# A change to a kernel

A Trainium2 kernel in raw Bass. Each change is traced through the code before it is run; then its result is given, and at the end why.

## The inputs

From the reference program:

~~~python
kernel_name = 'mk_audio_tower_d1_tok_audfeat256_r4_e3303e'
~~~

The reference program's inputs, by name, type and shape:

~~~text
x: float32 [32, 1, 10240]
L0_tok_conv0_w: float32 [128, 1, 10]
L0_tok_conv0_b: float32 [128]
L0_tok_conv1_w: float32 [128, 128, 8]
L0_tok_conv1_b: float32 [128]
L0_tok_conv2_w: float32 [128, 128, 4]
L0_tok_conv2_b: float32 [128]
L0_tok_conv3_w: float32 [128, 128, 4]
L0_tok_conv3_b: float32 [128]
L0_tok_n0_w: float32 [128]
L0_tok_n0_b: float32 [128]
L0_tok_n1_w: float32 [128]
L0_tok_n1_b: float32 [128]
L0_tok_n2_w: float32 [128]
L0_tok_n2_b: float32 [128]
L0_tok_n3_w: float32 [128]
L0_tok_n3_b: float32 [128]
L0_tok_n4_w: float32 [128]
L0_tok_n4_b: float32 [128]
L0_tok_mlp_w1: float32 [128, 512]
L0_tok_mlp_b1: float32 [512]
L0_tok_mlp_w2: float32 [512, 512]
L0_tok_mlp_b2: float32 [512]
L0_tok_mlp_w3: float32 [512, 1]
L0_tok_mlp_b3: float32 [1]
L0_attn_W_qkv: float32 [64, 192]
L0_attn_b_qkv: float32 [192]
L0_attn_W_out: float32 [64, 64]
L0_attn_b_out: float32 [64]
L0_ffn_route_id: int32 [64]
L0_ffn_Wi: float32 [128, 64]
L0_ffn_bi: float32 [128]
L0_ffn_Wr: float32 [2, 16, 128, 128]
L0_ffn_br: float32 [2, 16, 128]
L0_ffn_Ws: float32 [2, 1, 128, 128]
L0_ffn_bs: float32 [2, 1, 128]
L0_ffn_Wo: float32 [64, 128]
L0_ffn_bo: float32 [64]
~~~

## The kernel

This version passes the check below. Parts that the changes do not touch are left out, as marked.

~~~python
from contextlib import ExitStack
import numpy as np
import concourse.bass as bass
from concourse import mybir
F32 = mybir.dt.float32
F32R = mybir.dt.float32r
I32 = mybir.dt.int32
ALU = mybir.AluOpType
ACT = mybir.ActivationFunctionType
AX = mybir.AxisListType.X
B, L = 32, 10240
C = 128
# ... lines 13 to 15 left out
PH = 8
NW = T0 // PH
TAPS0, STRIDE0, PAD0 = 10, 5, 3
KX = TAPS0 * PH
KQ = KX + PH
K0 = KQ + 1
N = 2 * NW
W1P = T1 // 2 + 2
W2P = T2 + 2
DM = 512
MC = DM // C
TN = T3 // 2
D = 64
TOPK = T3 // 2
RG = 2
NR = GB * RG
TOK = 64
E = 16
# ... lines 34 to 36 left out
RAMP = 640
PHASE = RAMP + TN + 1
SAME = PHASE + PH
HALF = SAME + KQ
ROWNO = HALF + 32
NCONST = ROWNO + 1
CEN = TAPS0 + 4
GAIN, OFFS = CEN, CEN + 5
MB1, MB2, MW3 = CEN + 10, CEN + 14, CEN + 18
BS, BI, B3 = CEN + 22, CEN + 24, CEN + 25
NVEC = CEN + 26
def at(group, per, k):
    i, off = group
    c = off * per + k
    return c if i is None else i * per + c
def build(nc, a):
    with ExitStack() as ctx:
        def sb(name, shape, dt=F32):
            return ctx.enter_context(nc.sbuf_tensor(name, shape, dt))
        def ps(name):
            return ctx.enter_context(nc.psum_tensor(name, [128, 512], F32))
        def sem(name):
            return ctx.enter_context(nc.semaphore(name))
        cst = sb("cst", [128, NCONST])
        vec = sb("vec", [128, NVEC])
        cen = sb("cen", [128, CEN])
# ... lines 63 to 70 stand in the diff
        wch, wcl = sb("wch", [128, 16, 128], F32R), sb("wcl", [128, 16, 128], F32R)
        m1h, m1l = sb("m1h", [128, DM], F32R), sb("m1l", [128, DM], F32R)
        m2h, m2l = sb("m2h", [128, MC, DM], F32R), sb("m2l", [128, MC, DM], F32R)
        wqkvt = sb("wqkvt", [D, 3, D + 1])
        wqk = sb("wqk", [D + 1, D + 1])
        wvo = sb("wvo", [D + 1, D])
        wout = sb("wout", [D, D])
        bout = sb("bout", [128, D])
        wi = sb("wi", [D, 128])
        ws = sb("ws", [128, 2, 128])
        brt = sb("brt", [E, 2, 128])
        brh, brl = sb("brh", [E, 2, 128], F32R), sb("brl", [E, 2, 128], F32R)
        wo = sb("wo", [128, D])
        bo = sb("bo", [128, D])
        route_i = sb("route_i", [E, B * RG], I32)
        route_f = sb("route_f", [E, B * RG])
        route_c = sb("route_c", [1, B * RG])
        route_in = sb("route_in", [1, B * RG])
        pick = sb("pick", [1, B * RG], I32)
        onehot = sb("onehot", [E, B * RG], F32R)
        xt = [sb(f"xt{k}", [KQ, N]) for k in range(2)]
        quad = sb("quad", [KQ, N])
        eps0, rstd0, newt = (sb(x, [128, 32]) for x in ("eps0", "rstd0", "newt"))
        rst0w = sb("rst0w", [128, 4, KQ])
        xs = sb("xs", [K0, N])
        xh, xl = sb("xh", [K0, N], F32R), sb("xl", [K0, N], F32R)
        h0 = sb("h0", [128, 2, PH, 2, NW + 2], F32R)
# ... lines 98 to 110 left out
        g1 = [sb(f"g1_{m}", [128, 512]) for m in range(2)]
# ... lines 112 to 125 left out
        lv = sb("lv", [128, GB])
        lr = sb("lr", [128, GB])
        lx = sb("lx", [128, GB, D])
        lxt = sb("lxt", [D + 1, 512])
# ... lines 130 to 142 left out
        hc = sb("hc", [128, GB, D])
        l2x = sb("l2x", [128, GB, D])
        l2t = lxt[0:D, :]
        ub = sb("ub", [128, 3, 512])
# ... lines 147 to 163 stand in the diff
        s_xs, s_xh, s_xl = sem("x_scaled"), sem("x_high"), sem("x_low")
        s_c0, s_h0h, s_h0l, s_pad0 = sem("conv0"), sem("h0_high"), sem("h0_low"), sem("h0_pads")
        s_c1, s_c2, s_c3 = sem("conv1"), sem("conv2"), sem("conv3")
        s_conv = {1: s_c1, 2: s_c2, 3: s_c3}
        s_pad1, s_pad2 = sem("h1_pads"), sem("h2_pads")
        ns = {n: {x: sem(f"n{n}_{x}") for x in ("y", "sq", "var", "eps", "rstd", "rb", "z", "act", "hi", "lo")}
              for n in KINDS}
        PER = {1: 4, 2: 2, 3: 1, 4: 1}
        s_ft, s_fsum, s_fmean, s_ftc = sem("fT"), sem("f_sum"), sem("f_mean"), sem("fT_centred")
        s_m1, s_g1, s_g1h, s_g1l = sem("mlp1"), sem("gelu1"), sem("gelu1_high"), sem("gelu1_low")
        s_m2, s_g2, s_g2sum, s_m3, s_exp3, s_sig = sem("mlp2"), sem("gelu2"), sem("gelu2_summed"), sem("mlp3"), sem("exp3"), sem("sigmoid")
        s_tot, s_impn, s_cum, s_over, s_wm = sem("total"), sem("imp_normed"), sem("cumsum"), sem("over"), sem("wmat_product")
        s_wmat, s_pool, s_hb = sem("wmat"), sem("pooled"), sem("h_plus_bout")
        s_ln, s_lr, s_lx, s_lxp, s_lxt = (sem(x) for x in ("ln_stats", "ln_rstd", "ln_x", "ln_xT_product", "ln_xT"))
        s_qkvp, s_q, s_v, s_sp, s_s = (sem(x) for x in ("qkv_product", "queries", "v", "score_product", "scores"))
        s_top, s_sm, s_e, s_etp, s_et = (sem(x) for x in ("topk", "masked", "exp", "expT_product", "expT"))
        s_op, s_ha = sem("attn_product"), sem("attn_added")
# ... lines 181 to 196 stand in the diff
        def nxt(group):
# ... lines 198 to 211 stand in the diff
                    sp.wait_ge(s_xs, at(group, 2, k + 1 - 2))
                n = off * 2 + k if i is None else i * 2 + (off * 2 + k)
                src = a["x"][n, :, :] if i is None else a["x"][bass.ds(n, 1), :, :].rearrange("a r n -> (a r) n")
                sp.dma_start(xt[k][0:KX, :], src).then_inc(s_x[k], 16)
            def load_experts(group):
                i, off = group
                for n in range(NR):
                    c = off * NR + n if i is None else i * NR + (off * NR + n)
                    src = pick[0:1, c:c + 1] if i is None else pick[0:1, bass.ds(c, 1)]
                    x = sp.value_load(src, min_val=0, max_val=E)
                    sp.dma_start(wr[:, n, :, :], a["wr"][bass.ds(x, 1), :, :, :].rearrange("e p l o -> (e p) l o"))\
                      .then_inc(s_wr, 16)
            def store(group):
                i, off = group
                sp.wait_ge(s_res, at(group, 1, 1))
                src = res[:, :, :]
                n = off * GB if i is None else i * GB + off * GB
                o = a["out"][bass.ds(n, GB), :, :] if i is not None else a["out"][n:n + GB, :, :]
# ... lines 230 to 236 stand in the diff
                    load_x(nxt(gf), 1)
                if gd:
                    store(gd)
                if gc:
# ... lines 241 to 246 stand in the diff
            body(None, (None, NG - 1), (None, NG - 2), (None, NG - 3))
            body(None, None, (None, NG - 1), (None, NG - 2))
            body(None, None, None, (None, NG - 1))
            sp.wait_ge(s_x[1], 16 * (NG + 1))
            sp.wait_ge(s_out, 16 * NG)
        @block.tensor
# ... lines 253 to 266 stand in the diff
                    pe.wait_ge(s_xs, at(group, 2, k))
                mm(pF[0:KQ, :], gram[:, :], xt[k][:, :]).then_inc(s_quad, 1)
            def var0(group, k):
                pe.wait_ge(s_quadx, at(group, 2, k + 1))
                for b in range(4):
                    m = mm(pF[:, PH * b:PH * b + PH], quad[:, 128 * b:128 * b + 128],
                           cst[0:KQ, PHASE:PHASE + PH])
                m.then_inc(s_var0, 1)
            def spread0(group, k):
                pe.wait_ge(s_rst0w, at(group, 2, k + 1))
                for b in range(4):
                    m = mm(pF[0:KQ, 128 * b:128 * b + 128], rst0w[:, b, :], ident)
                m.then_inc(s_rb0, 1)
            def split3(out, wh, wl, xhi, xlo, first=True, last=True):
                mm(out, wh, xhi, first, False)
                mm(out, wh, xlo, False, False)
                return mm(out, wl, xhi, False, last)
            def conv0(group, k, js, before):
# ... lines 285 to 287 left out
                for j in js:
                    if j >= 3:
                        pe.wait_ge(s_h0l, at(group, 2 * PH, PH * k + j - 2))
                    elif before and before[j]:
                        n, value = before[j]
# ... lines 293 to 298 stand in the diff
                for t in taps:
                    p = 4 * r - 2 + t
                    o = 1 + p // PH
                    m = split3(pC[r][:, :], wch[:, t, :], wcl[:, t, :], h0[:, 0, p % PH, :, o:o + NW],
                               h0[:, 1, p % PH, :, o:o + NW], t == 0, t == 7)
# ... lines 304 to 309 stand in the diff
                    pe.wait_ge(s_h0l, at(front[0], 2 * PH, PH * front[1] + 6))
                for t in range(4):
                    r, o = (t + 1) % 2, (0 if t == 0 else 2 if t == 3 else 1)
                    m = split3(pC[2][:, :], wch[:, 8 + t, :], wcl[:, 8 + t, :], h1[:, 0, r, :, o:o + T2],
                               h1[:, 1, r, :, o:o + T2], t == 0, t == 3)
                m.then_inc(s_c2, 1)
            def var(n, group, idx, buf=0, blocks=4):
                pe.wait_ge(ns[n]["sq"], at(group, PER[n], idx))
                for b in range(blocks):
                    m = mm(var_bank[n][buf][:, b:b + 1], sq[n][buf][:, 128 * b:128 * b + 128], cst[:, ONES:ONES + 1])
                m.then_inc(ns[n]["var"], 1)
            def spread(n, group, idx, bank, blocks=4):
                pe.wait_ge(ns[n]["rstd"], at(group, PER[n], idx))
                for b in range(blocks):
                    m = mm(bank[:, 128 * b:128 * b + 128], rstd[n][:, b:b + 1].to_broadcast([128, 128]), ident)
                m.then_inc(ns[n]["rb"], 1)
            def conv3(group, gc):
                pe.wait_ge(ns[2]["lo"], at(group, 2, 2))
# ... lines 328 to 330 left out
                for t in range(4):
                    m = split3(pM[0][:, :], wch[:, 12 + t, :], wcl[:, 12 + t, :], h2[:, 0, :, t:t + 2 * T3 - 1:2],
                               h2[:, 1, :, t:t + 2 * T3 - 1:2], t == 0, t == 3)
                m.then_inc(s_c3, 1)
            def f_transposes(group):
                pe.wait_ge(ns[3]["act"], at(group, 1, 1))
                for b in range(GB):
                    m = nc.tensor.transpose(pM[1][:, 128 * b:128 * b + 128], f[:, 128 * b:128 * b + 128], ident)
                m.then_inc(s_ft, 1)
            def mlp1(group, ms):
                pe.wait_ge(ns[3]["lo"], at(group, 1, 1))
                for m_ in ms:
# ... lines 343 to 347 left out
                    split3(pM[m_ % 2][:, :], m1h[:, w], m1l[:, w], fh[:, :], fl[:, :]).then_inc(s_m1, 1)
# ... lines 349 to 364 left out
            def total(group):
                pe.wait_ge(s_sig, at(group, 1, 1))
                mm(pM[1][:, 0:GB], cst[:, ONES:ONES + 128], imp[:, :]).then_inc(s_tot, 1)
            def cumsum(group):
                pe.wait_ge(s_impn, at(group, 1, 1))
                mm(pM[1][:, 0:GB], cst[:, TRI:TRI + 128], impn[:, :]).then_inc(s_cum, 1)
            def shares(group):
                pe.wait_ge(s_over, at(group, 1, 1))
                mm(pM[0][:, 0:GB * TN], cst[:, SHIFT:SHIFT + 128], diff[:, :, :]).then_inc(s_wm, 1)
# ... lines 374 to 383 left out
            def qkv(group, gd):
# ... lines 385 to 387 left out
                mm(pT[1][0:D + 1, :], wqk[:, :], lxt[:, :]).then_inc(s_qkvp, 1)
# ... lines 389 to 402 left out
            def attend(group):
                pe.wait_ge(s_et, at(group, 1, 1))
                for b in range(GB):
                    m = mm(pT[0][:, D * b:D * b + D], eT[:, b, :], v[:, b, :])
                m.then_inc(s_op, 1)
            def x2_transposes(group):
                wait_apart(pe, s_lx, at(group, 2, 2))
                for b in range(GB):
                    m = nc.tensor.transpose(pT[1][0:D, 128 * b:128 * b + 128], l2x[:, b, :], ident)
                m.then_inc(s_lxp, 1)
            def ffn_in(group):
                pe.wait_ge(s_lxt, at(group, 2, 2))
                mm(pT[0][:, :], wi[:, :], l2t[:, :]).then_inc(s_fp, 1)
            def ffn_layer(group, l):
# ... lines 417 to 420 left out
                p = pT[1 - l]
                mm(p[:, :], ws[:, l, :], u[l][:, :], True, False)
                hot = onehot[:, off * NR:off * NR + NR] if i is None else onehot[:, bass.ds(i * NR + off * NR, NR)]
                for n in range(NR):
                    w = slice(TOK * n, TOK * n + TOK)
                    nc.tensor.matmul(p[:, w], wr[:, n, l, :], u[l][:, w], start=False, stop=False,
                                     skip_group_check=True)
                hot = hot.unsqueeze(2).to_broadcast([E, NR, TOK])
                nc.tensor.matmul(p[:, :], brl[:, l, :], hot, start=False, stop=False)
                nc.tensor.matmul(p[:, :], brh[:, l, :], hot, start=False, stop=True).then_inc(s_fp, 1)
            def ffn_out(group):
                pe.wait_ge(s_u, at(group, 3, 3))
                for b in range(GB):
                    m = mm(pT[1][:, D * b:D * b + D], u[2][:, 128 * b:128 * b + 128], wo[:, :])
                m.then_inc(s_fp, 1)
            def body(gf, gb, gc, gd):
                ng = gf and nxt(gf)
                before = gb and ((1, at(gb, 4, 3)), (1, at(gb, 4, 4)), (2, at(gb, 2, 1)))
# ... lines 439 to 444 stand in the diff
                if gd: e_transposes(gd)
                if gf: conv0(gf, 0, (6, 7), None)
                if gf: var0(gf, 1)
# ... lines 448 to 457 left out
                if gb: spread(2, gb, 2, pC[2])
# ... lines 459 to 464 left out
                if gf: spread(1, gf, 1, pC[0])
# ... lines 466 to 469 left out
                if gf: spread(1, gf, 2, pC[1])
# ... lines 471 to 493 left out
                if gf: spread(2, gf, 1, pC[2])
                if gf: var(1, gf, 3, 0)
                if gb: mlp2(gb, (1,))
                if gf: conv1(gf, 1, 1, range(4, 8))
                if gb: mlp2(gb, (2,))
                if gf: spread(1, gf, 3, pC[0])
# ... lines 500 to 510 stand in the diff
                body((i, 3), (i, 2), (i, 1), (i, 0))
            body(None, (None, NG - 1), (None, NG - 2), (None, NG - 3))
            body(None, None, (None, NG - 1), (None, NG - 2))
            body(None, None, None, (None, NG - 1))
        @block.scalar
        def _(sc):
            def do(out, in_, func, **k):
                return nc.scalar.activation(out, in_, func, **k)
            def x_high(group, k):
                sc.wait_ge(s_xs, at(group, 2, k + 1))
                do(xh[0:KQ, :], xs[0:KQ, :], ACT.Copy).then_inc(s_xh, 1)
            def relu0(group, k, js):
                for j in js:
                    sc.wait_ge(s_c0, at(group, 2 * PH, PH * k + j + 1))
                    do(h0[:, 0, j, :, 1:1 + NW], pC[j % 3][:, :].rearrange("p (b w) -> p b w", b=2), ACT.Relu)\
                        .then_inc(s_h0h, 1)
            def squares(n, group, idx, src, buf=0, cols=512):
                sc.wait_ge(s_pool if n == 4 else s_conv[n], at(group, PER[n], idx))
                nb = len(y[n])
                if n < 3 and not (group[0] is None and group[1] * PER[n] + idx <= nb):
                    sc.wait_ge(ns[n]["lo"], at(group, PER[n], idx - nb))
                bias = {} if n == 4 else {"bias": cen[:, TAPS0 + n:TAPS0 + n + 1]}
                do(y[n][buf][:, 0:cols], src, ACT.Identity, **bias).then_inc(ns[n]["y"], 1)
                do(sq[n][buf][:, 0:cols], src, ACT.Square, **bias).then_inc(ns[n]["sq"], 1)
            def relu(n, group, idx, cols=512):
                sc.wait_ge(ns[n]["z"], at(group, PER[n], idx))
                x = y[n][(idx - 1) % len(y[n])][:, 0:cols]
                do(x, x, ACT.Relu, bias=vec[:, OFFS + n:OFFS + n + 1],
                   scale=vec[:, GAIN + n:GAIN + n + 1]).then_inc(ns[n]["act"], 1)
            def gelu1(group, ms):
                for m in ms:
                    sc.wait_ge(s_m1, at(group, MC, m + 1))
                    if m >= 2:
                        sc.wait_ge(s_g1l, at(group, MC, m - 1))
                    do(g1[m % 2][:, :], pM[m % 2][:, :], ACT.Gelu, bias=vec[:, MB1 + m:MB1 + m + 1]).then_inc(s_g1, 1)
            def gelu2(group, ms):
                for m in ms:
                    sc.wait_ge(s_m2, at(group, MC, m + 1))
                    do(g2[:, m, :], pM[m % 2][:, :], ACT.Gelu, bias=vec[:, MB2 + m:MB2 + m + 1]).then_inc(s_g2, 1)
            def exp3(group):
                sc.wait_ge(s_m3, at(group, 1, 1))
                do(sig[:, 0, :], pM[0][:, 0:GB], ACT.Exp, bias=neg3[:, :], scale=-1.0).then_inc(s_exp3, 1)
            def x_rows(group, second):
                sc.wait_ge(s_lxp, at(group, 2, 1 + second))
                do((l2t if second else lxt)[0:D, :], pT[second][0:D, :], ACT.Copy).then_inc(s_lxt, 1)
            def q_rows(group):
                sc.wait_ge(s_qkvp, at(group, 2, 1))
                do(qT[:, :], pT[1][0:D + 1, :], ACT.Copy).then_inc(s_q, 1)
            def v_rows(group):
                sc.wait_ge(s_qkvp, at(group, 2, 2))
                do(v[:, :, :], pT[0][:, 0:GB * D].rearrange("p (b d) -> p b d", b=GB), ACT.Copy).then_inc(s_v, 1)
            def copy_scores(group):
                sc.wait_ge(s_sp, at(group, 1, 1))
                do(s[:, :, :], pT[1][:, :].rearrange("p (b d) -> p b d", b=GB), ACT.Copy, scale=float(D) ** -0.5)\
                    .then_inc(s_s, 1)
            def exps(group):
                sc.wait_ge(s_sm, at(group, 1, 1))
# ... lines 568 to 570 left out
            def e_rows(group):
                sc.wait_ge(s_etp, at(group, 1, 1))
                do(eT[:, :, :], pT[0][:, :].rearrange("p (b d) -> p b d", b=GB), ACT.Copy).then_inc(s_et, 1)
            def ffn_relu(group, l):
                sc.wait_ge(s_fp, at(group, 4, l + 1))
                b = vec[:, BI:BI + 1] if l == 0 else vec[:, BS + l - 1:BS + l]
                do(u[l][:, :], pT[l % 2][:, :], ACT.Relu, bias=b).then_inc(s_u, 1)
            def body(gf, gb, gc, gd):
# ... lines 579 to 585 left out
                if gb: squares(2, gb, 2, pC[2][:, :])
                if gd: x_rows(gd, 1)
                if gf: squares(1, gf, 1, pC[0][:, :], 0)
# ... lines 589 to 593 left out
                if gf: squares(1, gf, 2, pC[1][:, :], 1)
# ... lines 595 to 607 left out
                if gf: squares(2, gf, 1, pC[2][:, :])
                if gb: gelu1(gb, range(MC))
                if gf: squares(1, gf, 3, pC[0][:, :], 0)
                if gf: x_high(ng, 0)
                if gb: gelu2(gb, (0,))
                if gf: relu(2, gf, 1)
                if gb: gelu2(gb, (1,))
                if gf: squares(1, gf, 4, pC[1][:, :], 1)
# ... lines 616 to 623 stand in the diff
            with sc.Fori(0, LOOPS) as i:
                body((i, 3), (i, 2), (i, 1), (i, 0))
            body(None, (None, NG - 1), (None, NG - 2), (None, NG - 3))
            body(None, None, (None, NG - 1), (None, NG - 2))
            body(None, None, None, (None, NG - 1))
        @block.vector
        def _(ve):
            V = nc.vector
            count = [0]
            def step(ins):
# ... lines 634 to 688 stand in the diff
            def eps_0(group, k):
                ve.wait_ge(s_var0, at(group, 2, k + 1))
                V.tensor_scalar(eps0[:, :], pF[:, 0:32], 1.0 / (C - 1), EPS, ALU.mult, ALU.add)\
# ... lines 692 to 694 left out
            def root0(group, k):
                n = [k * STEPS]
                def link(ins):
                    n[0] += 1
                    ins.then_inc(s_rstd0, 1)
                    ve.wait_ge(s_rstd0, at(group, 2 * STEPS, n[0]))
                ve.wait_ge(s_eps0, at(group, 2, k + 1))
                link(V.tensor_scalar(rstd0[:, :].bitcast(I32), eps0[:, :].bitcast(I32), -0.5, float(0x5f3759df),
                                     ALU.mult, ALU.add))
                for _ in range(3):
                    link(V.tensor_tensor(newt[:, :], rstd0[:, :], rstd0[:, :], ALU.mult))
                    link(V.scalar_tensor_tensor(out=newt[:, :], in0=newt[:, :], scalar=-0.5, in1=eps0[:, :],
                                                op0=ALU.mult, op1=ALU.mult))
                    link(V.scalar_tensor_tensor(out=rstd0[:, :], in0=newt[:, :], scalar=1.5, in1=rstd0[:, :],
                                                op0=ALU.add, op1=ALU.mult))
            def spread_0(group, k):
                V.tensor_copy(rst0w[:, :, :].rearrange("p b (t j) -> p b t j", j=PH),
                              rstd0[:, :].rearrange("p (b j) -> p b j", j=PH).unsqueeze(2)
                              .to_broadcast([128, 4, TAPS0 + 1, PH])).then_inc(s_rst0w, 1)
            def scale_x(group, k):
                ve.wait_ge(s_rb0, at(group, 2, k + 1))
                V.tensor_tensor(xs[0:KQ, :], xt[k][:, :], pF[0:KQ, :], ALU.mult).then_inc(s_xs, 1)
            def low0(group, k, js):
                for j in js:
                    ve.wait_ge(s_h0h, at(group, 2 * PH, PH * k + j + 1))
                    V.scalar_tensor_tensor(out=h0[:, 1, j, :, 1:1 + NW],
                                           in0=pC[j % 3][:, :].rearrange("p (b w) -> p b w", b=2), scalar=0.0,
                                           in1=h0[:, 0, j, :, 1:1 + NW].bitcast(F32), op0=ALU.max,
                                           op1=ALU.subtract).then_inc(s_h0l, 1)
# ... lines 724 to 731 left out
            def centre_f(group):
                ve.wait_ge(s_ft, at(group, 1, 1))
                p = pM[1][:, :].rearrange("p (b c) -> p b c", b=GB)
                V.tensor_reduce(fsum[:, :], p, AX, ALU.add).then_inc(s_fsum, 1)
                ve.wait_ge(s_fsum, at(group, 1, 1))
                V.tensor_scalar(fmean[:, :], fsum[:, :], 1.0 / C, None, ALU.mult).then_inc(s_fmean, 1)
                ve.wait_ge(s_fmean, at(group, 1, 1))
                V.tensor_tensor(ftc[:, :, :], p, fmean[:, :].unsqueeze(2).to_broadcast([128, GB, 128]),
                                ALU.subtract).then_inc(s_ftc, 1)
# ... lines 741 to 745 left out
            def sum_g2(group, ms):
                for m in ms:
                    ve.wait_ge(s_g2, at(group, MC, m + 1))
                    w = vec[:, MW3 + m:MW3 + m + 1]
                    if m == 0:
                        V.tensor_scalar(g2sum[:, :], g2[:, m, :], w, None, ALU.mult).then_inc(s_g2sum, 1)
                    else:
                        ve.wait_ge(s_g2sum, at(group, MC, m))
                        V.scalar_tensor_tensor(out=g2sum[:, :], in0=g2[:, m, :], scalar=w, in1=g2sum[:, :],
                                               op0=ALU.mult, op1=ALU.add).then_inc(s_g2sum, 1)
            def chain(s_done, per):
                k = [0]
                def link(group, ins, wait=True):
                    k[0] += 1
                    ins.then_inc(s_done, 1)
# ... lines 761 to 763 left out
            def sigmoid(group):
# ... lines 765 to 768 left out
                V.tensor_scalar(imp[:, :], sig[:, 2, :], TEMP, None, ALU.add).then_inc(s_sig, 1)
            def normalise(group):
# ... lines 771 to 773 left out
                V.scalar_tensor_tensor(out=impn[:, :], in0=imp[:, :], scalar=float(TN), in1=rtot[:, :],
                                       op0=ALU.mult, op1=ALU.mult).then_inc(s_impn, 1)
# ... lines 776 to 788 left out
            def ln_stats(group, src, which):
# ... lines 790 to 795 left out
                V.tensor_scalar(lv[:, :], mv[:, :, 1], EPS, None, ALU.add).then_inc(s_ln, 1)
# ... lines 797 to 810 left out
            def topk(group, rounds):
                for r in rounds:
                    if r == 0:
                        wait_apart(ve, s_s, at(group, 1, 1))
                    src = s if r == 0 else swork
                    for b in range(GB):
                        if r:
                            wait_apart(ve, s_top, at(group, TOPS, (2 * r - 1) * GB + b + 1))
                        V.max(top[:, b, :], src[:, b, :]).then_inc(s_top, 1)
                    if r < NTOP - 1:
                        for b in range(GB):
                            wait_apart(ve, s_top, at(group, TOPS, 2 * r * GB + b + 1))
                            V.match_replace(swork[:, b, :], top[:, b, :], src[:, b, :], NEG).then_inc(s_top, 1)
            TOPS = (2 * NTOP - 1) * GB
            def mask(group):
                ve.wait_ge(s_top, at(group, TOPS, TOPS))
                link = chain(s_chain["mask"], GB + 1)
                for b in range(GB):
                    link(group, V.scalar_tensor_tensor(out=s[:, b, :], in0=s[:, b, :], scalar=top[:, b, 7:8],
                                                       in1=s[:, b, :], op0=ALU.is_ge, op1=ALU.mult), b == GB - 1)
                link(group, V.tensor_reduce(smax[:, :], s[:, :, :], AX, ALU.max))
                V.tensor_scalar(nmax[:, :], smax[:, :], -1.0, None, ALU.mult).then_inc(s_sm, 1)
            def add_attn(group):
# ... lines 834 to 839 left out
                for b in range(GB):
                    x = V.scalar_tensor_tensor(out=ha[:, b, :], in0=pT[0][:, D * b:D * b + D], scalar=rden[:, b:b + 1],
                                               in1=hb[:, b, :], op0=ALU.mult, op1=ALU.add)
                x.then_inc(s_ha, 1)
            def result(group):
                ve.wait_ge(s_hc, at(group, 1, 1))
                ve.wait_ge(s_fp, at(group, 4, 4))
                V.tensor_tensor(res[:, :, :], pT[1][:, 0:GB * D].rearrange("p (b d) -> p b d", b=GB), hc[:, :, :],
                                ALU.add).then_inc(s_res, 1)
            def body(gf, gb, gc, gd):
# ... lines 850 to 857 left out
                if gd: add_attn(gd)
                if gd: ln2_stats(gd)
                if gf: eps_0(gf, 1)
                if gd: ln_apply(gd, ha, l2x, 2)
# ... lines 862 to 867 stand in the diff
                if gf: eps(1, gf, 1, 0)
                if gc: norm(4, gc, 1, pM[0], cols=GB * TN)
                if gf: norm(1, gf, 1, pC[0], 0)
# ... lines 871 to 873 left out
                if gf: norm(1, gf, 2, pC[1], 1)
# ... lines 875 to 878 left out
                if gb: norm(3, gb, 1, pM[0])
                if gf: low0(gf, 1, (3, 4, 5))
                if gb: centre_f(gb)
# ... lines 882 to 887 stand in the diff
                if gf: eps(2, gf, 1)
                if gf: scale_x(ng, 0)
                if gb: sum_g2(gb, (0,))
                if gc: topk(gc, range(4, 5))
                if gf: norm(2, gf, 1, pC[2])
# ... lines 893 to 895 left out
                if gf: norm(1, gf, 3, pC[0], 0)
                if gf: eps(1, gf, 4, 1)
                if gc: topk(gc, range(7, 8))
                if gc: mask(gc)
                if gb: sum_g2(gb, (2,))
# ... lines 901 to 909 stand in the diff
            with ve.Fori(0, LOOPS) as i:
                body((i, 3), (i, 2), (i, 1), (i, 0))
            body(None, (None, NG - 1), (None, NG - 2), (None, NG - 3))
# ... lines 913 to 915 left out
        def _(po):
            G = nc.gpsimd
            def root(out, in_):
                return G.tensor_tensor(out, in_, cst[:, HALF:HALF + in_.shape[1]], ALU.pow)
            def keep(out, in_):
                return G.tensor_scalar(out, in_, 1.0, 0.0, ALU.mult, ALU.add)
            def x_low(group, k):
                po.wait_ge(s_xh, at(group, 2, k + 1))
                G.tensor_tensor(xl[0:KQ, :], xs[0:KQ, :], xh[0:KQ, :].bitcast(F32), ALU.subtract).then_inc(s_xl, 1)
            def rootn(n, group, idx, blocks=4):
                po.wait_ge(ns[n]["eps"], at(group, PER[n], idx))
                root(rstd[n][:, 0:blocks], vare[n][:, 0:blocks]).then_inc(ns[n]["rstd"], 1)
            def pads0(group, k):
                wait_apart(po, s_h0l, at(group, 2 * PH, PH * k + PH))
                for dj, dw, sj, sw in ((6, 0, 2, 1), (7, 0, 1, 1), (0, NW + 1, 6, NW), (1, NW + 1, 5, NW)):
                    x = keep(h0[:, :, dj, :, dw:dw + 1], h0[:, :, sj, :, sw:sw + 1].bitcast(F32))
                x.then_inc(s_pad0, 1)
            def splitn(n, group, idx, hi, lo, src):
                wait_apart(po, ns[n]["act"], at(group, PER[n], idx))
                keep(hi, src).then_inc(ns[n]["hi"], 1)
                po.wait_ge(ns[n]["hi"], at(group, PER[n], idx))
                G.tensor_tensor(lo, src, hi.bitcast(F32), ALU.subtract).then_inc(ns[n]["lo"], 1)
# ... lines 938 to 940 left out
            def pads1(group, k):
                wait_apart(po, ns[1]["lo"], at(group, 4, 2 * k + 2))
# ... lines 943 to 945 left out
            def split2(group, k):
# ... lines 947 to 949 left out
                wait_apart(po, ns[2]["lo"], at(group, 2, k + 1))
# ... lines 951 to 955 left out
            def high1(group, ms):
                for m in ms:
                    wait_apart(po, s_g1, at(group, MC, m + 1))
                    keep(g1h[:, m, :], g1[m % 2][:, :]).then_inc(s_g1h, 1)
            def add_bout(group, gd):
                po.wait_ge(ns[4]["act"], at(group, 1, 1))
                if gd:
                    po.wait_ge(s_ha, at(gd, 1, 1))
                G.tensor_tensor(hb[:, :, :], h[:, 0:GB * D].rearrange("p (b n) -> p b n", b=GB),
                                bout[:, :].unsqueeze(1).to_broadcast([128, GB, D]), ALU.add).then_inc(s_hb, 1)
            def add_bo(group):
                po.wait_ge(s_ha, at(group, 1, 1))
                G.tensor_tensor(hc[:, :, :], ha[:, :, :], bo[:, :].unsqueeze(1).to_broadcast([128, GB, D]),
                                ALU.add).then_inc(s_hc, 1)
            def ln_root(group, which):
                po.wait_ge(s_ln, at(group, 2, which))
                root(lr[:, :], lv[:, :]).then_inc(s_lr, 1)
            def body(gf, gb, gc, gd):
# ... lines 974 to 994 left out
                if gf: split2(gf, 0)
                if gf: rootn(1, gf, 3)
                if gf: rootn(1, gf, 4)
# ... lines 998 to 1005 stand in the diff
            with po.Fori(0, LOOPS) as i:
                body((i, 3), (i, 2), (i, 1), (i, 0))
            body(None, (None, NG - 1), (None, NG - 2), (None, NG - 3))
            body(None, None, (None, NG - 1), (None, NG - 2))
            body(None, None, None, (None, NG - 1))
def shape_constants():
    c = np.zeros((128, NCONST), np.float32)
    r = np.arange(128)
    c[:, IDENT:IDENT + 128] = np.eye(128)
    c[:, TRI:TRI + 128] = r[:, None] <= r[None, :]
    c[:, SHIFT:SHIFT + 128] = np.eye(128) - np.eye(128, k=1)
    c[:, MEANS:MEANS + 128] = 1.0 / C
# ... lines 1018 to 1024 stand in the diff
    return c
def kernel(**inputs):
    import concourse.bacc as bacc
    from concourse.bass_utils import run_bass_kernel_spmd
    p = {k.replace("L0_", ""): np.asarray(x) for k, x in inputs.items()}
    x = np.pad(p["x"][:, 0, :], ((0, 0), (PAD0, PAD0)), mode="reflect")
    at_ = (STRIDE0 * PH * np.arange(NW)[None, None, :] + STRIDE0 * np.arange(PH)[None, :, None]
           + np.arange(TAPS0)[:, None, None])
    win = x[:, at_].reshape(B // 2, 2, KX, NW).transpose(0, 2, 1, 3).reshape(B // 2, KX, N)
    win = np.pad(win, ((0, 2), (0, 0), (0, 0)))
    col = lambda v: v.reshape(-1, 128).T
    vecs = np.concatenate(
        [p["tok_conv0_w"][:, 0, :]] + [p[f"tok_conv{n}_b"][:, None] for n in range(4)]
        + [p[f"tok_n{n}_w"][:, None] for n in range(5)] + [p[f"tok_n{n}_b"][:, None] for n in range(5)]
        + [col(p["tok_mlp_b1"]), col(p["tok_mlp_b2"]), col(p["tok_mlp_w3"]), col(p["ffn_bs"][0, 0]),
           col(p["ffn_bs"][1, 0]), col(p["ffn_bi"]), np.broadcast_to(p["tok_mlp_b3"][None, :], (128, 1))], axis=1)
    wconv = np.concatenate([p[f"tok_conv{n}_w"].transpose(1, 2, 0) for n in (1, 2, 3)], axis=1)
    arrays = {
        "consts": shape_constants(),
        "vecs": vecs,
# ... lines 1045 to 1051 stand in the diff
        "wi": p["ffn_Wi"].T,
        "ws": p["ffn_Ws"][:, 0].transpose(2, 0, 1),
        "brt": p["ffn_br"].transpose(1, 0, 2),
        "wo": p["ffn_Wo"].T,
        "bo": np.broadcast_to(p["ffn_bo"][None, :], (128, D)),
        "route": np.broadcast_to(p["ffn_route_id"][None, :], (E, B * RG)),
        "wr": np.pad(p["ffn_Wr"].transpose(1, 3, 0, 2), ((0, 1), (0, 0), (0, 0), (0, 0))),
        "x": win,
    }
    arrays = {k: np.ascontiguousarray(v) for k, v in arrays.items()}
# ... lines 1062 to 1064 left out
    a["out"] = nc.dram_tensor("out", (B, C, TN), F32, kind="ExternalOutput").ap()
# ... lines 1066 to 1068 left out
~~~

## The check

Each version is built for the chip and then run in the instruction-level simulator with its race detector on. The run must end, and the outputs must be finite and agree with the reference within bounds. A version can fail by a data race, a semaphore race, a deadlock, NaN or inf, wrong values, a read of memory that it has not written, or a refusal by the build. The simulator fills memory that was never written with NaN and refuses most reads of bytes that still belong to an earlier tile.

## Change 1, to the kernel above

~~~diff
--- before.py
+++ after.py
@@ -63,8 +63,8 @@
         neg3 = sb("neg3", [128, 1])
         ident = cst[:, IDENT:IDENT + 128]
         w0rep = sb("w0rep", [128, KQ])
-        w0gain = sb("w0gain", [128, KQ])
-        w0t = sb("w0t", [KQ, 128])
+        w0gain = sb("w0gain", [128, K0])
+        w0th, w0tl = sb("w0th", [K0, 128], F32R), sb("w0tl", [K0, 128], F32R)
         gram = sb("gram", [KQ, KQ])
         w0h, w0l = sb("w0h", [K0, PH, 128], F32R), sb("w0l", [K0, PH, 128], F32R)
         wc_mean = sb("wc_mean", [128, 16])
@@ -147,17 +147,18 @@
         u = [ub[:, n, :] for n in range(3)]
         wr = sb("wr", [128, NR, 2, 128])
         res = sb("res", [128, GB, D])
-        w0 = ub[0:K0, 0:2, :].rearrange("p a (j c) -> p (a j) c", c=128)
         wc_raw = g2[:, :, :].rearrange("p m (t c) -> p (m t) c", c=128)
-        m1raw = y[1][0]
+        m1raw = g1[0]
         m2raw = wr[:, :, :, :].rearrange("p (k n) l c -> p k (n l c)", k=MC)
         pF, pC = ps("pF"), [ps(f"pC{n}") for n in range(3)]
         pM = [ps("pM0"), ps("pM1")]
         pT = [ps("pT0"), ps("pT1")]
         var_bank = {1: pC, 2: [pC[2]], 3: [pM[0]], 4: [pM[1]]}
-        s_const, s_setup, s_row = sem("const_loaded"), sem("setup_pe"), sem("ones_rows_set")
-        s_w0row, s_mlpw = sem("w0_row_loaded"), sem("mlp_weights_loaded")
-        s_dset, s_ready = sem("setup_dve"), sem("setup_done")
+        s_const, s_wcload, s_small = sem("const_loaded"), sem("conv_weights_loaded"), sem("small_weights_loaded")
+        s_mlpw, s_setup, s_dset = sem("mlp_weights_loaded"), sem("setup_pe"), sem("setup_dve")
+        s_rows, s_ready = sem("ones_rows_set"), sem("buffers_set")
+        s_w0l, s_wcc, s_wch, s_wcl = (sem(x) for x in ("w0_low", "conv_weights_centred", "conv_weights_high", "conv_weights_low"))
+        s_rest = sem("later_weights_ready")
         s_x = [sem(f"x_loaded{k}") for k in range(2)]
         s_quad, s_quadx, s_var0, s_eps0 = sem("quad"), sem("quad_times_x"), sem("var0"), sem("eps0")
         s_rstd0, s_rst0w, s_rb0 = sem("rstd0"), sem("rstd0_spread"), sem("rstd0_on_rows")
@@ -181,16 +182,15 @@
         s_hc = sem("ha_plus_bo")
         s_fp, s_u, s_res, s_out, s_wr = (sem(x) for x in ("ffn_product", "ffn_relu", "result", "stored", "experts_loaded"))
         s_chain = {x: sem(f"chain_{x}") for x in ("sigmoid", "total", "over", "ln1", "ln2", "mask", "den")}
-        LOADS = [(cst[:, :], a["consts"]), (vec[:, :], a["vecs"]), (wc_raw[:, :, :], a["wconv"]),
-                 (wqkvt[:, :, :], a["wqkvt"]), (wout[:, :], a["wout"]), (bout[:, :], a["bout"]),
+        SMALL = [(wqkvt[:, :, :], a["wqkvt"]), (wout[:, :], a["wout"]), (bout[:, :], a["bout"]),
                  (wi[:, :], a["wi"]), (ws[:, :, :], a["ws"]), (brt[:, :, :], a["brt"]), (wo[:, :], a["wo"]),
                  (bo[:, :], a["bo"]), (route_i[:, :], a["route"])]
-        LOADED = 16 * len(LOADS)
+        CT1 = 8
         block = ctx.enter_context(nc.Block())
         def wait_apart(engine, semaphore, value):
             if not isinstance(value, int):
                 value = engine.to_reg(value)
-            engine.wait_ge(s_ready, 2)
+            engine.wait_ge(s_ready, 1)
             engine.wait_ge(semaphore, value)
         PRE, FIRST = (None, 0), (None, 1)
         LOOPS = NG - 3
@@ -198,14 +198,9 @@
             return group[0], group[1] + 1
         @block.sync
         def _(sp):
-            for dst, src in LOADS:
-                sp.dma_start(dst, src).then_inc(s_const, 16)
-            sp.dma_start(m1raw[:, :], a["m1"]).then_inc(s_mlpw, 16)
-            sp.dma_start(m2raw[:, :, :], a["m2"]).then_inc(s_mlpw, 16)
-            sp.wait_ge(s_ready, 1)
-            for j in range(PH):
-                sp.dma_start(w0[KQ:K0, j, :], a["off0"]).then_inc(s_w0row, 16)
-            sp.wait_ge(s_row, 2)
+            sp.dma_start(vec[:, :], a["vecs"]).then_inc(s_const, 16)
+            sp.dma_start(cst[:, :], a["consts"]).then_inc(s_const, 16)
+            sp.wait_ge(s_rows, 2)
             def load_x(group, k, first=False):
                 i, off = group
                 if not first:
@@ -230,7 +225,12 @@
                 sp.dma_start(o.rearrange("b c n -> c b n"), src).then_inc(s_out, 16)
                 sp.wait_ge(s_out, at(group, 16, 16))
             load_x(PRE, 0, True)
+            sp.dma_start(wc_raw[:, :, :], a["wconv"]).then_inc(s_wcload, 16)
             load_x(PRE, 1, True)
+            for dst, src in SMALL:
+                sp.dma_start(dst, src).then_inc(s_small, 16)
+            sp.dma_start(m1raw[:, :], a["m1"]).then_inc(s_mlpw, 16)
+            sp.dma_start(m2raw[:, :, :], a["m2"]).then_inc(s_mlpw, 16)
             def body(gf, gb, gc, gd):
                 if gf:
                     load_x(nxt(gf), 0)
@@ -241,6 +241,7 @@
                     load_experts(gc)
             body(PRE, None, None, None)
             body(FIRST, PRE, None, None)
+            sp.wait_ge(s_rest, 3)
             body((None, 2), FIRST, PRE, None)
             with sp.Fori(0, LOOPS) as i:
                 body((i, 3), (i, 2), (i, 1), (i, 0))
@@ -253,14 +254,16 @@
         def _(pe):
             def mm(out, lhs, rhs, start=True, stop=True):
                 return nc.tensor.matmul(out, lhs, rhs, start=start, stop=stop)
-            pe.wait_ge(s_const, LOADED)
+            pe.wait_ge(s_const, 32)
             mm(pM[0][:, 0:CEN], cst[:, MEANS:MEANS + 128], vec[:, 0:CEN]).then_inc(s_setup, 1)
-            pe.wait_ge(s_dset, 2)
+            pe.wait_ge(s_dset, 3)
             mm(pF[0:KQ, 0:KQ], w0rep[:, :], w0rep[:, :]).then_inc(s_setup, 1)
-            pe.wait_ge(s_dset, 3)
-            nc.tensor.transpose(pC[0][0:KQ, 0:128], w0gain[:, :], ident).then_inc(s_setup, 1)
-            mm(pT[0][0:D + 1, 0:D + 1], wqkvt[:, 0, :], wqkvt[:, 1, :])
-            mm(pT[1][0:D + 1, 0:D], wqkvt[:, 2, :], wout[:, :]).then_inc(s_setup, 1)
+            pe.wait_ge(s_dset, 4)
+            nc.tensor.transpose(pC[0][0:K0, 0:128], w0gain[:, :], ident).then_inc(s_setup, 1)
+            def fold_attention():
+                pe.wait_ge(s_small, 16 * len(SMALL))
+                mm(pT[0][0:D + 1, 0:D + 1], wqkvt[:, 0, :], wqkvt[:, 1, :])
+                mm(pT[1][0:D + 1, 0:D], wqkvt[:, 2, :], wout[:, :]).then_inc(s_setup, 1)
             def quad_form(group, k):
                 pe.wait_ge(s_x[k], at(group, 16, 16))
                 if not (group is PRE and k == 0):
@@ -293,6 +296,8 @@
                         pe.wait_ge(ns[n]["z"], value)
                     split3(pC[j % 3][:, :], w0h[:, j, :], w0l[:, j, :], xh[:, :], xl[:, :]).then_inc(s_c0, 1)
             def conv1(group, k, r, taps):
+                if group is PRE and k == r == 0 and taps[0] == 0:
+                    pe.wait_ge(s_wcl, 1)
                 if r == 0 and taps[0] == 0:
                     pe.wait_ge(s_h0l, at(group, 2 * PH, PH * k + PH))
                     pe.wait_ge(s_pad0, at(group, 2, k + 1))
@@ -304,6 +309,8 @@
                 if taps[-1] == 7:
                     m.then_inc(s_c1, 1)
             def conv2(group, k, front):
+                if group is PRE and k == 0:
+                    pe.wait_ge(s_wcl, 2)
                 pe.wait_ge(ns[1]["lo"], at(group, 4, 2 * k + 2))
                 pe.wait_ge(s_pad1, at(group, 2, k + 1))
                 if front:
@@ -439,6 +446,7 @@
                 if gf: conv0(gf, 0, (0,), before)
                 if gf: conv0(gf, 0, (1, 2), before)
                 if gf: quad_form(gf, 1)
+                if gf is PRE: fold_attention()
                 if gc: mlp3(gc)
                 if gf: conv0(gf, 0, (3, 4, 5), None)
                 if gc: total(gc)
@@ -500,11 +508,14 @@
                 if gf: var(1, gf, 4, 1)
                 if gb: mlp2(gb, (3,))
                 if gf: spread(1, gf, 4, pC[1])
-            pe.wait_ge(s_ready, 2)
+            pe.wait_ge(s_dset, 5)
             quad_form(PRE, 0)
             var0(PRE, 0)
             spread0(PRE, 0)
+            pe.wait_ge(s_dset, 8)
+            pe.wait_ge(s_w0l, 1)
             body(PRE, None, None, None)
+            pe.wait_ge(s_rest, 3)
             body(FIRST, PRE, None, None)
             body((None, 2), FIRST, PRE, None)
             with pe.Fori(0, LOOPS) as i:
@@ -616,8 +627,15 @@
                 if gf: relu(1, gf, 3)
                 if gb: gelu2(gb, (2, 3))
                 if gc: exps(gc)
-            sc.wait_ge(s_ready, 2)
+            def conv_high(n):
+                sc.wait_ge(s_wcc, n + 1)
+                t = slice(CT1 * n, CT1 * n + CT1)
+                do(wch[:, t, :], wc_raw[:, t, :], ACT.Copy).then_inc(s_wch, 1)
+            sc.wait_ge(s_const, 32)
+            conv_high(0)
+            sc.wait_ge(s_ready, 1)
             x_high(PRE, 0)
+            conv_high(1)
             body(PRE, None, None, None)
             body(FIRST, PRE, None, None)
             body((None, 2), FIRST, PRE, None)
@@ -634,55 +652,55 @@
                 count[0] += 1
                 ins.then_inc(s_dset, 1)
                 ve.wait_ge(s_dset, count[0])
+            def split(hi, lo, x):
+                step(V.tensor_copy(hi, x))
+                step(V.tensor_tensor(lo, x, hi.bitcast(F32), ALU.subtract))
+            ve.wait_ge(s_const, 32)
+            step(V.tensor_copy(w0gain[:, KQ:K0], vec[:, OFFS:OFFS + 1]))
             ve.wait_ge(s_setup, 1)
             step(V.tensor_tensor(cen[:, :], vec[:, 0:CEN], pM[0][:, 0:CEN], ALU.subtract))
             step(V.tensor_copy(w0rep[:, :].rearrange("p (t j) -> p t j", j=PH),
                                cen[:, 0:TAPS0 + 1].unsqueeze(2).to_broadcast([128, TAPS0 + 1, PH])))
-            step(V.tensor_scalar(w0gain[:, :], w0rep[:, :], vec[:, GAIN:GAIN + 1], None, ALU.mult))
+            step(V.tensor_scalar(w0gain[:, 0:KQ], w0rep[:, :], vec[:, GAIN:GAIN + 1], None, ALU.mult))
             ve.wait_ge(s_setup, 2)
             step(V.tensor_tensor(gram[:, :], pF[0:KQ, 0:KQ], cst[0:KQ, SAME:SAME + KQ], ALU.mult))
             ve.wait_ge(s_setup, 3)
-            step(V.tensor_copy(w0t[:, :], pC[0][0:KQ, 0:128]))
-            for j in range(PH):
-                ins = V.tensor_scalar(w0[0:KQ, j, :], w0t[:, :], cst[0:KQ, PHASE + j:PHASE + j + 1], None, ALU.mult)
-            ins.then_inc(s_ready, 1)
-            V.memset(xt[0][64:KQ, :], 1.0).then_inc(s_row, 1)
-            V.memset(xt[1][64:KQ, :], 1.0).then_inc(s_row, 1)
-            step(V.memset(xs[:, :], 1.0))
-            step(V.tensor_copy(xh[:, :], xs[:, :]))
-            step(V.memset(xs[:, :], 0.0))
-            step(V.tensor_copy(xl[:, :], xs[:, :]))
-            step(V.memset(lxt[D:D + 1, :], 1.0))
-            step(V.tensor_scalar(neg3[:, :], vec[:, B3:B3 + 1], -1.0, None, ALU.mult))
-            ve.wait_ge(s_setup, 4)
-            step(V.tensor_copy(wqk[:, :], pT[0][0:D + 1, 0:D + 1]))
-            step(V.tensor_copy(wvo[:, :], pT[1][0:D + 1, 0:D]))
-            step(V.tensor_copy(route_f[:, :], route_i[:, :]))
-            step(V.tensor_scalar(onehot[:, :], route_f[:, :], cst[0:E, ROWNO:ROWNO + 1], None, ALU.is_equal))
-            step(V.tensor_scalar(route_in[:, :], route_f[0:1, :], 0.0, None, ALU.is_ge))
-            step(V.tensor_scalar(route_c[:, :], route_f[0:1, :], float(E), None, ALU.is_lt))
-            step(V.tensor_tensor(route_in[:, :], route_in[:, :], route_c[:, :], ALU.mult))
-            step(V.tensor_scalar(route_c[:, :], route_f[0:1, :], 0.0, float(E), ALU.max, ALU.min))
-            step(V.tensor_scalar(route_c[:, :], route_c[:, :], -float(E), None, ALU.add))
-            step(V.tensor_tensor(route_c[:, :], route_c[:, :], route_in[:, :], ALU.mult))
-            step(V.tensor_scalar(pick[:, :], route_c[:, :], float(E), None, ALU.add))
-            for l in range(2):
-                step(V.tensor_tensor(ws[:, l, :], ws[:, l, :], ident, ALU.add))
-            step(V.tensor_reduce(wc_mean[:, :], wc_raw[:, :, :], AX, ALU.add))
-            step(V.tensor_scalar(wc_mean[:, :], wc_mean[:, :], 1.0 / C, None, ALU.mult))
-            step(V.tensor_tensor(wc_raw[:, :, :], wc_raw[:, :, :],
-                                 wc_mean[:, :].unsqueeze(2).to_broadcast([128, 16, 128]), ALU.subtract))
-            def split(hi, lo, x):
-                step(V.tensor_copy(hi, x))
-                step(V.tensor_tensor(lo, x, hi.bitcast(F32), ALU.subtract))
-            split(brh[:, :, :], brl[:, :, :], brt[:, :, :])
-            split(wch[:, :, :], wcl[:, :, :], wc_raw[:, :, :])
-            ve.wait_ge(s_mlpw, 32)
-            split(m1h[:, :], m1l[:, :], m1raw[:, :])
-            split(m2h[:, :, :], m2l[:, :, :], m2raw[:, :, :])
-            ve.wait_ge(s_w0row, 16 * PH)
-            split(w0h[:, :, :], w0l[:, :, :], w0[:, :, :])
-            V.memset(lv[:, :], 1.0).then_inc(s_ready, 1)
+            split(w0th[:, :], w0tl[:, :], pC[0][0:K0, 0:128])
+            step(V.tensor_tensor(w0h[:, :, :], w0th[:, :].bitcast(F32).unsqueeze(1).to_broadcast([K0, PH, 128]),
+                                 cst[0:K0, PHASE:PHASE + PH].unsqueeze(2).to_broadcast([K0, PH, 128]), ALU.mult))
+            def conv_means(n):
+                ve.wait_ge(s_wcload, 16)
+                t = slice(CT1 * n, CT1 * n + CT1)
+                step(V.tensor_reduce(wc_mean[:, t], wc_raw[:, t, :], AX, ALU.add))
+                step(V.tensor_scalar(wc_mean[:, t], wc_mean[:, t], 1.0 / C, None, ALU.mult))
+            def conv_centre(n):
+                t = slice(CT1 * n, CT1 * n + CT1)
+                V.tensor_tensor(wc_raw[:, t, :], wc_raw[:, t, :],
+                                wc_mean[:, t].unsqueeze(2).to_broadcast([128, CT1, 128]), ALU.subtract)\
+                    .then_inc(s_wcc, 1)
+            def later_small():
+                step(V.tensor_scalar(neg3[:, :], vec[:, B3:B3 + 1], -1.0, None, ALU.mult))
+                ve.wait_ge(s_setup, 4)
+                step(V.tensor_copy(wqk[:, :], pT[0][0:D + 1, 0:D + 1]))
+                step(V.tensor_copy(wvo[:, :], pT[1][0:D + 1, 0:D]))
+                step(V.tensor_copy(route_f[:, :], route_i[:, :]))
+                step(V.tensor_scalar(onehot[:, :], route_f[:, :], cst[0:E, ROWNO:ROWNO + 1], None, ALU.is_equal))
+                step(V.tensor_scalar(route_in[:, :], route_f[0:1, :], 0.0, None, ALU.is_ge))
+                step(V.tensor_scalar(route_c[:, :], route_f[0:1, :], float(E), None, ALU.is_lt))
+                step(V.tensor_tensor(route_in[:, :], route_in[:, :], route_c[:, :], ALU.mult))
+                step(V.tensor_scalar(route_c[:, :], route_f[0:1, :], 0.0, float(E), ALU.max, ALU.min))
+                step(V.tensor_scalar(route_c[:, :], route_c[:, :], -float(E), None, ALU.add))
+                step(V.tensor_tensor(route_c[:, :], route_c[:, :], route_in[:, :], ALU.mult))
+                step(V.tensor_scalar(pick[:, :], route_c[:, :], float(E), None, ALU.add))
+                for l in range(2):
+                    step(V.tensor_tensor(ws[:, l, :], ws[:, l, :], ident, ALU.add))
+                split(brh[:, :, :], brl[:, :, :], brt[:, :, :])
+                V.memset(lv[:, :], 1.0).then_inc(s_rest, 1)
+            def later_mlp():
+                ve.wait_ge(s_mlpw, 32)
+                for hi, lo, raw in ((m1h[:, :], m1l[:, :], m1raw[:, :]), (m2h[:, :, :], m2l[:, :, :], m2raw[:, :, :])):
+                    step(V.tensor_copy(hi, raw))
+                    V.tensor_tensor(lo, raw, hi.bitcast(F32), ALU.subtract).then_inc(s_rest, 1)
             def quad_x(group, k):
                 ve.wait_ge(s_quad, at(group, 2, k + 1))
                 V.tensor_tensor(quad[:, :], pF[0:KQ, :], xt[k][:, :], ALU.mult).then_inc(s_quadx, 1)
@@ -862,6 +880,7 @@
                 if gc: copy_shares(gc)
                 if gf: spread_0(gf, 1)
                 if gb: eps(2, gb, 2)
+                if gf is PRE: later_small()
                 if gf: scale_x(gf, 1)
                 if gb: norm(2, gb, 2, pC[2])
                 if gc: eps(4, gc, 1, blocks=2)
@@ -882,6 +901,7 @@
                 if gf: low0(gf, 1, (6, 7))
                 if gf: eps_0(ng, 0)
                 if gf: spread_0(ng, 0)
+                if gf is PRE: later_mlp()
                 if gc: topk(gc, range(0, 2))
                 if gb: low1(gb, range(MC))
                 if gc: topk(gc, range(2, 4))
@@ -901,9 +921,13 @@
                 if gf: norm(1, gf, 4, pC[1], 1)
                 if gb: sum_g2(gb, (3,))
             quad_x(PRE, 0)
+            conv_means(0)
             eps_0(PRE, 0)
             spread_0(PRE, 0)
+            conv_centre(0)
             scale_x(PRE, 0)
+            conv_means(1)
+            conv_centre(1)
             body(PRE, None, None, None)
             body(FIRST, PRE, None, None)
             body((None, 2), FIRST, PRE, None)
@@ -998,8 +1022,31 @@
                 if gf: split1(gf, 1, 0)
                 if gf: split1(gf, 1, 1)
                 if gf: pads1(gf, 1)
-            po.wait_ge(s_ready, 2)
+            G.memset(xt[0][64:KQ, :], 1.0).then_inc(s_rows, 1)
+            G.memset(xt[1][64:KQ, :], 1.0).then_inc(s_rows, 1)
+            po.wait_ge(s_rows, 2)
+            G.memset(xs[:, :], 1.0).then_inc(s_rows, 1)
+            po.wait_ge(s_rows, 3)
+            keep(xh[:, :], xs[:, :]).then_inc(s_rows, 1)
+            po.wait_ge(s_rows, 4)
+            G.memset(xs[:, :], 0.0).then_inc(s_rows, 1)
+            po.wait_ge(s_rows, 5)
+            keep(xl[:, :], xs[:, :]).then_inc(s_rows, 1)
+            po.wait_ge(s_rows, 6)
+            G.memset(lxt[D:D + 1, :], 1.0).then_inc(s_ready, 1)
+            def conv_low(n):
+                po.wait_ge(s_wch, n + 1)
+                t = slice(CT1 * n, CT1 * n + CT1)
+                G.tensor_tensor(wcl[:, t, :], wc_raw[:, t, :], wch[:, t, :].bitcast(F32), ALU.subtract)\
+                    .then_inc(s_wcl, 1)
+            po.wait_ge(s_ready, 1)
+            po.wait_ge(s_dset, 7)
+            G.tensor_tensor(w0l[:, :, :], w0tl[:, :].bitcast(F32).unsqueeze(1).to_broadcast([K0, PH, 128]),
+                            cst[0:K0, PHASE:PHASE + PH].unsqueeze(2).to_broadcast([K0, PH, 128]), ALU.mult)\
+                .then_inc(s_w0l, 1)
             x_low(PRE, 0)
+            conv_low(0)
+            conv_low(1)
             body(PRE, None, None, None)
             body(FIRST, PRE, None, None)
             body((None, 2), FIRST, PRE, None)
@@ -1018,7 +1065,7 @@
     c[:, ONES:ONES + 128] = 1.0
     c[:, RAMP:RAMP + TN] = -np.arange(TN)
     c[:, RAMP + TN] = -1e30
-    c[:, PHASE:PHASE + PH] = r[:, None] % PH == np.arange(PH)
+    c[:, PHASE:PHASE + PH] = (r[:, None] % PH == np.arange(PH)) | (r[:, None] == KQ)
     c[:, SAME:SAME + KQ] = r[:, None] % PH == np.arange(KQ)[None, :] % PH
     c[:, HALF:HALF + 32] = -0.5
     c[:, ROWNO] = r
@@ -1045,7 +1092,6 @@
         "wconv": wconv,
         "m1": p["tok_mlp_w1"],
         "m2": p["tok_mlp_w2"].reshape(MC, 128, DM).transpose(1, 0, 2),
-        "off0": p["tok_n0_b"][None, :],
         "wqkvt": np.concatenate([p["attn_W_qkv"], p["attn_b_qkv"][None, :]]).T.reshape(3, D, D + 1).transpose(1, 0, 2),
         "wout": p["attn_W_out"],
         "bout": np.broadcast_to(p["attn_b_out"][None, :], (128, D)),
~~~

### Trace

1. The diff, in order.
- `w0gain` grows to [128, K0]. `w0t` becomes `w0th`/`w0tl`, both [K0,128] F32R.
- The `w0` view of `ub` goes. `m1raw` moves from `y[1][0]` to `g1[0]`.
- New semaphores are `s_wcload, s_small, s_rows, s_w0l, s_wcc, s_wch, s_wcl, s_rest`. `s_row` and `s_w0row` go.
- `wait_apart` waits for `s_ready` 1 instead of 2.
- SP: `vec` and `cst` load first, then a wait for `s_rows` 2, then x, `wc_raw`, x, SMALL and the MLP weights. A wait for `s_rest` 3 precedes the third body.
- PE: `s_dset` thresholds 3, 4, 5 and 8, `fold_attention`, and waits on `s_wcl`, `s_w0l` and `s_rest`. The startup `s_ready` wait is removed.
- ScalarE: `conv_high(0)`, a wait for `s_ready` 1, `x_high`, `conv_high(1)`.
- DVE: setup is cut up. The memsets of `xt`, `xs`, `xh`, `xl` and `lxt` leave DVE, and `conv_means`/`conv_centre` are interleaved with the first front.
- Pool: takes those memsets, plus `w0l` and `conv_low`.
- Constants: PHASE gains ones on row KQ. `off0` is dropped.

2. `s_dset` counts. The w0gain column is 1, `cen` 2, `w0rep` 3, `w0gain[:, 0:KQ]` 4, `gram` 5, `w0th` 6, `w0tl` 7, `w0h` 8. PE waits 3 before the gram product, 4 before the transpose, 5 before `quad_form(PRE, 0)` and 8 before conv0. Pool waits 7 before reading `w0tl`. Each threshold matches its producer, and every `step` waits for its own increment, so no count is met by another instruction.

3. Values of the offset row. KX = 80, KQ = 88, K0 = 89. Row 88 of the transpose is `vec[:, OFFS]`, the n0 bias that `off0` carried. PHASE row 88 is now 1 in all eight columns, so each `w0h[88, j, :]` is the high part of the bias. Rows 0..87 keep the 0/1 mask. Multiplying the split halves by 0 or 1 equals splitting the product. `SAME` is separate and `gram` reads only rows 0..87. The numbers hold.

4. Does `m1raw = g1[0]` collide? It is [128,512], the shape of `m1`. Its next writer is ScalarE's `gelu1`, after `s_m1`. PE issues those products only after `pe.wait_ge(s_rest, 3)`, and the third increment comes after the last MLP split. `s_rest` is raised once in `later_small` and twice in `later_mlp`, so 3 is exact. `m2raw` lies in `wr`; `load_experts` first runs in SP's third body, behind `sp.wait_ge(s_rest, 3)`. `pick` is covered by the same wait.

5. Conv weights. `wc_raw` lies in `g2`. DVE waits `s_wcload` 16, takes the means as `step`s, and centres with an increment of `s_wcc`. ScalarE waits `s_wcc` n+1 and writes `wch`; Pool waits `s_wch` n+1 and writes `wcl`. The halves are taps 0..7 and 8..15. conv1 reads taps 0..7 after `s_wcl` 1, and conv2 reads 8..11 after `s_wcl` 2; conv3 comes later with 12..15. `gelu2` overwrites `g2` only downstream of PE work that has passed `s_wcl` 2.

6. Can startup deadlock? SP needs `s_rows` 2 from Pool, which waits for nothing. PE needs `s_x[0]` and `s_dset` 5. DVE's `conv_means(0)` needs the `wc_raw` DMA, which SP issues right after the first x load. ScalarE's `conv_high(0)` needs `s_wcc` 1, which depends only on DVE and PE. `later_small` needs `s_setup` 4: `fold_attention` stands right after `quad_form(gf, 1)`, which needs `s_xs` 1, already raised by `scale_x(PRE, 0)`. No cycle appears.

7. Row buffers on Pool. The sequence is `xt[0]`, `xt[1]` (s_rows 1, 2), `memset(xs, 1.0)` (3), `keep(xh, xs)` (4), `memset(xs, 0.0)` (5), `keep(xl, xs)` (6), and `lxt` with `s_ready` 1. Who waits for each? SP waits 2, so the x loads into `xt` rows 0..79 are ordered. ScalarE waits `s_ready` 1 before `x_high` writes `xh`. Pool itself waits 6 and `s_ready` before `x_low`.

8. That leaves `xs`. DVE writes it in `scale_x(PRE, 0)`: `V.tensor_tensor(xs[0:KQ, :], xt[k][:, :], pF[0:KQ, :], ALU.mult)`. Its only wait is `ve.wait_ge(s_rb0, ...)`, value 1. Following backwards, `s_rb0` 1 comes from PE after `s_rst0w` 1, which is DVE's own. Before that are `s_var0`, `s_quadx`, `s_quad`, and PE's `s_dset` 5 and `s_x[0]` 16. `s_x[0]` follows SP's `s_rows` 2. So the latest Pool event known to DVE is the second `xt` memset. `s_wcload` leads to the same SP point.

9. Is another edge to `s_rows` 6 or `s_ready` 1 possible? PE's old `pe.wait_ge(s_ready, 2)` is gone, replaced by `s_dset` 5. The DVE startup lines `quad_x`, `conv_means(0)`, `eps_0`, `spread_0`, `conv_centre(0)`, `scale_x` show no `s_ready` wait, and `root0` uses only `s_eps0` and `s_rstd0`. ScalarE's `s_ready` wait comes before `x_high`, which itself waits for `s_xs`, after the write. Three lines in and after `eps_0` are left out and unchanged; nothing printed gives an edge there. Formerly the `xs` memsets were DVE `step`s ahead of the front.

10. The consequence is that Pool's `memset(xs, 1.0)`, `memset(xs, 0.0)` and the two `keep` reads touch rows 0..87 of `xs`, the bytes that `scale_x` writes. The Trainium skill's overview says each engine has its own instruction stream and they synchronise only through semaphores. Pool will probably finish long before, since DVE waits on DMAs, but nothing orders the pair. That is a write-write and a read-write race between DVE and Pool.

11. Remaining places. `lxt` row 64 is Pool's last memset; its readers come two bodies later, behind `wait_apart` and Pool-dependent work. The `lv` memset precedes `s_rest` 1, and PE passes `s_rest` 3 before the later groups that lead to `ln_stats`. Pool's `w0l` uses only SBUF operands, which is legal. SBUF growth is about half a KiB per partition.

12. Weighing: counts, values and aliases trace clean. The one gap is DVE's first write of `xs`, which no wait orders after Pool's initialisation of it. The values would probably come out right in simulated time, but the race detector should report the pair. The forecast is a data race on `xs`; the residual doubt is the left-out lines beside `eps_0`.

Verdict before the run: it fails with a data race (chance of passing: 14 in 100).

### Result

The version failed with a data race.

~~~text
RaceCondition: Single-core race (core 0)
WRITE(xs) without proper synchronization with prior op READ(xs) which is Pool instruction #11, but this WRITE is only synchronized with Pool instructions through #6.
Prior Instruction I-5191 :  PL TensorScalarPtr wait:S[ones_rows_set]>=5 out=[dt.float32r@xl_set:[[512, 89], [1, 512]]] in=[dt.float32@xs_set:[[512, 89], [1, 512]], 1, 0] op0=AluOpType.mult reverse0=False op1=AluOpType.add reverse1=False apply_transpose=False is_tensor_scalar_addr=False is_scalar_tensor_tensor=False is_tensor_tensor_scan=False negate_second_output=False  update:S[ones_rows_set]++1
Current Instruction I-3285 : DVE TensorTensor wait:S[rstd0_on_rows]>=1 out=[dt.float32@xs_set:[[512, 88], [1, 512]]] in=[dt.float32@xt0_set:[[512, 88], [1, 512]], dt.float32@pF_set:[[512, 88], [1, 512]]] op=AluOpType.mult  update:S[x_scaled]++1
~~~

## Trying a fix

Steps 8 to 10 already found this fault. The prior READ(xs), Pool #11 waiting for `ones_rows_set` 5, is `keep(xl[:, :], xs[:, :])`. The DVE write waiting for `rstd0_on_rows` 1 is `scale_x(PRE, 0)`, ordered only through Pool #6. It needs a wait for `s_ready` 1.

~~~diff
--- before.py
+++ after.py
@@ -926,4 +926,5 @@
             spread_0(PRE, 0)
             conv_centre(0)
+            ve.wait_ge(s_ready, 1)
             scale_x(PRE, 0)
             conv_means(1)
~~~

Pool raises `s_ready` only after its wait for `s_rows` 6, so both memsets and both copies precede the DVE write of `xs`. Pool waits for no other engine before that, so no cycle arises, and the semaphore has a single increment. The main risk is another startup race that this one hid, perhaps resting on left-out lines; the printed orders for `wc_raw`, `g1` and `pT` trace clean. Chance of passing: 84 in 100.

The patched version passed the check.

The run confirms the cure in the simulator; the patched version was not run on a chip. The wait orders Pool's initialising accesses of `xs` before `scale_x(PRE, 0)` and keeps the initialisation on Pool. It gives up the overlap of `scale_x(PRE, 0)` with Pool's `lxt` memset, which the race did not require: `ve.wait_ge(s_rows, 6)` at the same place would cover those accesses, though that form was not run.

## Why change 1 failed

The rule that decides the case comes from the Trainium skill's overview: engines are independent and ordered only through semaphores. Before the change, the `xs` initialisation ran as DVE `step`s, each waited on by its own `s_dset` count, ahead of `scale_x`.

A chip is exposed too: a late Pool memset would wipe scaled x. A late second `keep` alone would do no lasting harm, since Pool's own `x_low` rewrites rows 0..87 of `xl`.

The trace in hindsight. The forecast was right. Steps 8 to 10 decided it and hold: no path from the wait before `scale_x` reaches Pool's accesses of `xs`.

One statement in step 6 is false, without effect on the forecast: `s_wcc` 1 does not depend only on DVE and PE. `conv_centre(0)` stands after `conv_means(0)`, which waits for `s_wcload` 16, and after `quad_x(PRE, 0)`, which needs the x load; both loads follow SP's wait for Pool's `s_rows` 2. There is still no cycle.

Step 9 rested in part on the left-out lines beside `eps_0`; the failing run settles that they give no sufficient edge. Step 11's closing of `lxt` through `wait_apart` rests partly on left-out lines, and the patched version supports it in the simulator. Step 10's "probably finish long before" stays a guess, not run.

To carry over. When a buffer's initialisation moves to another engine, trace the first write or read of that buffer on each other engine back to the last initialising access that conflicts with it on the same bytes, not merely to an earlier count of the same semaphore.
